# Statistics pass of the GroupNorm: two of the sixteen chunks of each image move from the Vector engine to the Scalar engine

A Trainium2 kernel in raw Bass, reviewed for correctness before it was run.

## The reference

~~~python
import numpy as np
import jax
import jax.numpy as jnp
def _softmax(x, axis=-1):
    return jax.nn.softmax(x, axis=axis)
def _gelu(x):
    return jax.nn.gelu(x, approximate=True)
def _silu(x):
    return jax.nn.silu(x)
def _sigmoid(x):
    return jax.nn.sigmoid(x)
def _layernorm(x, axis=-1, eps=1e-5):
    m = jnp.mean(x, axis=axis, keepdims=True)
    v = jnp.var(x, axis=axis, keepdims=True)
    return (x - m) / jnp.sqrt(v + eps)
def _scatter_add(tgt, idx, src, axis=0):
    return tgt.at[idx].add(src)
def _segment_sum(src, seg, n):
    return jax.ops.segment_sum(src, seg, n)
kernel_name = 'mk_conv_preact_d1_conv_nchw64_3bdc3f'
def setup_inputs(seed: int = 0):
    np.random.seed(seed)
    _w = jnp.asarray
    def _rec_inputs():
        import jax
        import jax.numpy as jnp
        _gk = jax.random.key(seed)
        x = -7.791e-05 + 0.5477 * jax.random.normal(jax.random.fold_in(_gk, 1), (16, 64, 256, 256), jnp.float32)
        return x
    x = _rec_inputs()
    def _L0_conv_setup():
        import jax, jax.numpy as jnp
        import numpy as np
        EPS = 0.001
        key = jax.random.key(seed)
        k1, k2 = jax.random.split(key)
        B, C, W, H = (16, 64, 256, 256)
        x = jax.random.normal(k1, (B, C, W, H), dtype=jnp.float32)
        keep = (jax.random.uniform(k2, (B, W, H)) < 0.3).astype(jnp.float32)
        x = x * keep[:, None, :, :]
        return {'x': x}
    _L0_conv_all = _L0_conv_setup()
    _L0_conv_in = {k: v for k, v in _L0_conv_all.items() if k in ()}
    del _L0_conv_all
    return {
        "x": x,
    }
def reference(x):
    import jax
    import jax.numpy as jnp
    def _L0_conv_ref(x):
        import jax, jax.numpy as jnp
        import numpy as np
        EPS = 0.001
        B, C, W, H = x.shape
        x1 = x.sum(axis=1)
        m = x1 != 0
        mf = m.astype(x.dtype)
        n = mf.sum(axis=(1, 2))
        Nmax = n.max()
        pad = Nmax - n
        total = (B * Nmax).astype(x.dtype)
        x00 = x[:, :, 0, 0]
        sum_c = jnp.einsum('bcwh,bwh->c', x, mf) + jnp.einsum('bc,b->c', x00, pad)
        mean = sum_c / total
        d = x - mean[None, :, None, None]
        var = (jnp.einsum('bcwh,bwh->c', d * d, mf) + jnp.einsum('bc,b->c', (x00 - mean[None, :]) ** 2, pad)) / total
        inv = 1.0 / jnp.sqrt(var + EPS)
        xn = x * inv[None, :, None, None]
        out = jnp.where(m[:, None, :, :], xn, x)
        has_pad = (pad > 0)[:, None]
        out = out.at[:, :, 0, 0].set(jnp.where(has_pad, x00 * inv[None, :], out[:, :, 0, 0]))
        return out
    def _gn(v, G=32, eps=1e-5):
        B_, C_, H_, W_ = v.shape
        g = v.reshape(B_, G, C_ // G, H_, W_)
        m = jnp.mean(g, axis=(2, 3, 4), keepdims=True)
        s = jnp.var(g, axis=(2, 3, 4), keepdims=True)
        return ((g - m) / jnp.sqrt(s + eps)).reshape(v.shape)
    def _ln_c(v, eps=1e-6):
        m = jnp.mean(v, axis=1, keepdims=True)
        s = jnp.var(v, axis=1, keepdims=True)
        return (v - m) / jnp.sqrt(s + eps)
    def _ln_t(v, eps=1e-5):
        m = jnp.mean(v, axis=-1, keepdims=True)
        s = jnp.var(v, axis=-1, keepdims=True)
        return (v - m) / jnp.sqrt(s + eps)
    def _to_tokens(v):
        B_, C_, H_, W_ = v.shape
        return v.reshape(B_, C_, H_ * W_).transpose(0, 2, 1)
    def _from_tokens(t, like):
        B_, C_, H_, W_ = like.shape
        return t.transpose(0, 2, 1).reshape(B_, C_, H_, W_)
    x = x + _L0_conv_ref(_gn(x))
    return x
_drawn_inputs = setup_inputs
def setup_inputs(seed=0):
    import zlib
    import numpy as np
    out = dict(_drawn_inputs(seed))
    spreads = {}
    factors = {}
    for name, (base, spread) in spreads.items():
        noise = np.random.default_rng([zlib.crc32(name.encode()), seed]).standard_normal(out[name].shape)
        drawn = base * np.exp(spread * noise) if base else spread * noise
        out[name] = jnp.asarray(drawn.astype(out[name].dtype))
    for name, factor in factors.items():
        out[name] = (out[name] * factor).astype(out[name].dtype)
    return out
~~~

## The kernel before

This version passed the check below.

~~~python
from contextlib import ExitStack
import concourse.bass as bass
from concourse import mybir
ALU = mybir.AluOpType
ACT = mybir.ActivationFunctionType
F32 = mybir.dt.float32
BF16 = mybir.dt.bfloat16
U8 = mybir.dt.uint8
I32 = mybir.dt.int32
AX_X = mybir.AxisListType.X
P = 128
GROUPS = 32
GN_EPS = 1e-5
BN_EPS = 1e-3
RING = 16
SPARE = 6
SUB_BLOCKS = 2
G_BUFS = 4
MASK_LAG = 3
LEAD = 2
def norm_conv_kernel(nc: bass.Bass, x: bass.AP, out: bass.AP):
    B, C, W, H = x.shape
    HALVES = P // C
    N = W * H // HALVES
    BLOCKS = P // HALVES
    BLK = N // BLOCKS
    CHUNK = N // RING
    SUB = SUB_BLOCKS * BLK
    CHUNK_BLOCKS = CHUNK // BLK
    CHUNK_SUBS = CHUNK // SUB
    IMAGE_SUBS = N // SUB
    HALF_SUBS = IMAGE_SUBS // 2
    GROUP_P = P // GROUPS
    TILES = B * IMAGE_SUBS
    CONSTS = 11
    STORES = [B] * (RING - SPARE) + [B - 1] * SPARE + [1] * SPARE
    STATS = 6
    assert 2 * C == P and IMAGE_SUBS % G_BUFS == 0 and BLK <= 512 and CHUNK_SUBS * RING == IMAGE_SUBS and B >= 4 and LEAD <= CHUNK_SUBS
    x_rows = x.rearrange("b c w h -> b (c w h)").rearrange("b (p n) -> b p n", p=P)
    out_rows = out.rearrange("b c w h -> b (c w h)").rearrange("b (p n) -> b p n", p=P)
    ctx = ExitStack()
    with ctx:
        def sb(name, shape, dt=F32):
            return ctx.enter_context(nc.sbuf_tensor(name, shape, dt))
        def psum(name, shape):
            return ctx.enter_context(nc.psum_tensor(name, shape, F32))
        def sem(name):
            return ctx.enter_context(nc.semaphore(name))
        slots = sb("slots", [P, RING + SPARE, CHUNK])
        g = sb("g", [P, G_BUFS, SUB])
        nonzero = sb("nonzero", [P, B, BLK], U8)
        stats = sb("stats", [P, RING, CHUNK_BLOCKS * STATS])
        mean_var = sb("mean_var", [P, 2])
        ch_stats = sb("ch_stats", [P, 2, B])
        ch_mean = ch_stats[:, 0, :]
        ch_var = ch_stats[:, 1, :]
        group_mean = sb("group_mean", [P, B])
        group_rstd = sb("group_rstd", [P, B])
        dev = sb("dev", [P, B])
        work_a = sb("work_a", [P, B])
        work_b = sb("work_b", [P, B])
        group_var = sb("group_var", [P, B])
        group_std = sb("group_std", [P, B])
        col = sb("col", [P, 8])
        bn_mean, bn_sum, n_max, bn_var, bn_std, bn_w, bn_inv, inv_total = (col[:, i:i + 1] for i in range(8))
        n_part = sb("n_part", [P, B])
        carrier = sb("carrier", [P, 1])[:, :]
        n_row = sb("n_row", [P, 1])[:, :]
        left_out = sb("left_out", [1, 1], I32)
        parity = sb("parity", [P, HALVES, C])
        band = sb("band", [P, 2 * P])
        group_avg = sb("group_avg", [P, P])
        chan_avg = sb("chan_avg", [P, P])
        ones = sb("ones", [P, P])
        eps = sb("eps", [P, 2])
        first_x = sb("first_x", [P, B])
        first_g = sb("first_g", [P, B])
        first_m = sb("first_m", [P, B])
        first_out = sb("first_out", [P, B])
        pad = sb("pad", [P, B])
        has_pad = sb("has_pad", [P, B])
        tile_sums = sb("tile_sums", [P, 2])
        tile_acc = sb("tile_acc", [P, 1])[:, :]
        tile_x = slots[:, 0, 0:SUB]
        tile_y = slots[:, 1, 0:SUB]
        tile_c = slots[:, 2, 0:SUB]
        image_mask = slots[:, 3, :].bitcast(BF16)[:, 0:BLK]
        first_mask = sb("first_mask", [P, B], BF16)
        SPREAD_SLOTS = range(4, 4 + -(-BLOCKS * P * 2 // (CHUNK * 4)))
        spread = slots[:, SPREAD_SLOTS[0]:SPREAD_SLOTS[-1] + 1, :].rearrange("p s n -> p (s n)") \
            .bitcast(BF16)[:, 0:BLOCKS * P]
        pos_sum = [psum(f"pos_sum{i}", [P, BLK]) for i in range(2)]
        small_ps = psum("small_ps", [P, B])
        mask_ps = psum("mask_ps", [P, SUB_BLOCKS, 512])
        consts_ready = sem("consts_ready")
        band_ready = sem("band_ready")
        aggregated = sem("aggregated")
        kept = sem("kept")
        loaded = [sem(f"loaded{s}") for s in range(RING + SPARE)]
        stored = [sem(f"stored{s}") for s in range(RING + SPARE)]
        chunk_summed = sem("chunk_summed")
        dve_step = sem("dve_step")
        small_in = sem("small_in")
        small_out = sem("small_out")
        sqrt_in = sem("sqrt_in")
        sqrt_out = sem("sqrt_out")
        g_ready = sem("g_ready")
        g_summed = sem("g_summed")
        out_ready = sem("out_ready")
        mask_done = sem("mask_done")
        flag_ready = sem("flag_ready")
        spread_ready = sem("spread_ready")
        first_loaded = sem("first_loaded")
        first_spread = sem("first_spread")
        mask_given = sem("mask_given")
        first_done = sem("first_done")
        first_stored = sem("first_stored")
        tile_loaded = sem("tile_loaded")
        tile_mask = sem("tile_mask")
        tile_step = sem("tile_step")
        tile_used = sem("tile_used")
        tile_out = sem("tile_out")
        tile_stored = sem("tile_stored")
        def column_slot(o_is_first, o_is_second, c):
            if o_is_first:
                return c
            if o_is_second:
                return RING + c if c < SPARE else c - SPARE
            return (c - SPARE) % RING
        def columns(c):
            return slice(c * CHUNK, (c + 1) * CHUNK)
        def load(sp, b, c, s):
            sp.dma_start(slots[:, s, :], x_rows[b, :, columns(c)]).then_inc(loaded[s], 16)
        block = ctx.enter_context(nc.Block())
        @block.sync
        def _(sp):
            for c in range(RING):
                load(sp, 0, c, c)
            with sp.Fori(1, B) as b:
                for c in range(RING):
                    sp.wait_ge(chunk_summed, b * RING + (c + 1 - RING))
                    load(sp, b, c, c)
            for c in range(RING):
                s = column_slot(False, True, c)
                if c >= SPARE:
                    sp.wait_ge(stored[s], 16)
                load(sp, 0, c, s)
            with sp.Fori(1, B - 1) as b:
                for c in range(RING):
                    s = column_slot(False, False, c)
                    sp.wait_ge(stored[s], b * 16 + (16 if c >= SPARE else 0))
                    load(sp, b, c, s)
            for s in range(RING + SPARE):
                sp.wait_ge(stored[s], STORES[s] * 16)
            sp.wait_ge(flag_ready, 1)
            any_left_out = sp.value_load(left_out[0:1, 0:1], min_val=0, max_val=B * W * H)
            with sp.If(any_left_out > 0):
                with nc.allow_non_contiguous_dma("the first position of every channel"):
                    sp.dma_start(first_x[:, :], x_rows.rearrange("b p n -> p b n")[:, :, 0]).then_inc(first_loaded, 16)
                for sweep in range(2):
                    with sp.Fori(0, B) as b:
                        with sp.Fori(0, IMAGE_SUBS) as t:
                            sp.wait_ge(tile_used, b * IMAGE_SUBS + t + (sweep * TILES + 1))
                            sp.dma_start(tile_x, x_rows[b, :, bass.ds(t * SUB, SUB)]).then_inc(tile_loaded, 16)
                sp.sem_inc(tile_stored, 16)
                with sp.Fori(0, B) as b:
                    with sp.Fori(0, IMAGE_SUBS) as t:
                        sp.wait_ge(tile_used, b * IMAGE_SUBS + t + (2 * TILES + 1))
                        sp.dma_start(tile_x, x_rows[b, :, bass.ds(t * SUB, SUB)]).then_inc(tile_loaded, 16)
                        sp.wait_ge(tile_out, b * IMAGE_SUBS + t + 1)
                        sp.dma_start(out_rows[b, :, bass.ds(t * SUB, SUB)], tile_y).then_inc(tile_stored, 16)
                sp.wait_ge(tile_stored, (TILES + 1) * 16)
                sp.wait_ge(first_done, 1)
                with nc.allow_non_contiguous_dma("the first position of every channel"):
                    sp.dma_start(out_rows.rearrange("b p n -> p b n")[0:P:HALVES, :, 0],
                                 first_out[0:P:HALVES, :]).then_inc(first_stored, 16)
                sp.wait_ge(first_stored, 16)
            sp.nop()
        @block.gpsimd
        def _(pool):
            pool.memset(ones[:, :], 1.0).then_inc(consts_ready, 1)
            pool.memset(parity[:, :, :], 1.0).then_inc(consts_ready, 1)
            pool.memset(group_avg[:, :], 1.0 / GROUP_P).then_inc(consts_ready, 1)
            pool.memset(chan_avg[:, :], 1.0 / (HALVES * B)).then_inc(consts_ready, 1)
            pool.memset(eps[:, 0:1], GN_EPS).then_inc(consts_ready, 1)
            pool.memset(eps[:, 1:2], BN_EPS).then_inc(consts_ready, 1)
            pool.wait_ge(consts_ready, 6)
            pool.affine_select(out=parity[:, :, :], in_=parity[:, :, :], compare_op=ALU.is_equal, fill=0.0, base=0,
                               pattern=[[-1, HALVES], [-HALVES, C]], channel_multiplier=1).then_inc(consts_ready, 1)
            for base, step in ((0, 1), (None, -1)):
                for t, width in ((group_avg, GROUP_P), (chan_avg, HALVES)):
                    v = t[:, :].rearrange("p (i j) -> p i j", j=width)
                    pool.affine_select(out=v, in_=v, compare_op=ALU.is_ge, fill=0.0,
                                       base=width - 1 if base is None else base,
                                       pattern=[[-width * step, P // width], [0, width]],
                                       channel_multiplier=step).then_inc(consts_ready, 1)
                if step == 1:
                    pool.wait_ge(consts_ready, 9)
            pool.wait_ge(flag_ready, 1)
            any_left_out = pool.value_load(left_out[0:1, 0:1], min_val=0, max_val=B * W * H)
            with pool.If(any_left_out > 0):
                for s in SPREAD_SLOTS:
                    pool.wait_ge(stored[s], STORES[s] * 16)
                v = spread.rearrange("q (k c h) -> q k c h", c=C, h=HALVES)
                pool.memset(spread, 1.0).then_inc(spread_ready, 1)
                pool.wait_ge(spread_ready, 1)
                pool.affine_select(out=v, in_=v, compare_op=ALU.is_equal, fill=0.0, base=0,
                                   pattern=[[-HALVES, BLOCKS], [0, C], [-1, HALVES]],
                                   channel_multiplier=1).then_inc(spread_ready, 1)
            pool.nop()
        @block.scalar
        def _(act):
            act.wait_ge(consts_ready, CONSTS)
            act.wait_ge(small_out, 2)
            nc.scalar.activation(group_std[:, :], small_ps[:, :], ACT.Sqrt, bias=eps[:, 0:1]).then_inc(sqrt_out, 1)
            act.wait_ge(small_out, 4)
            nc.scalar.activation(bn_std, small_ps[:, 0:1], ACT.Sqrt, bias=eps[:, 1:2]).then_inc(sqrt_out, 1)
            def store(b, o, c, s):
                act.wait_ge(out_ready, o * IMAGE_SUBS + (c + 1) * CHUNK_SUBS)
                act.dma_start(out_rows[b, :, columns(c)], slots[:, s, :]).then_inc(stored[s], 16)
            for c in range(RING):
                store(B - 1, 0, c, column_slot(True, False, c))
            for c in range(RING):
                store(0, 1, c, column_slot(False, True, c))
            with act.Fori(1, B - 1) as b:
                for c in range(RING):
                    store(b, b + 1, c, column_slot(False, False, c))
            act.wait_ge(flag_ready, 1)
            any_left_out = act.value_load(left_out[0:1, 0:1], min_val=0, max_val=B * W * H)
            with act.If(any_left_out > 0):
                act.wait_ge(sqrt_in, 1)
                nc.scalar.activation(bn_std, bn_var, ACT.Sqrt).then_inc(sqrt_out, 1)
            act.nop()
        @block.tensor
        def _(pe):
            def small(n, lhsT, rhs, width):
                pe.wait_ge(small_in, n)
                nc.tensor.matmul(small_ps[:, 0:width], lhsT, rhs, start=True, stop=True).then_inc(small_out, 1)
            pe.wait_ge(consts_ready, CONSTS)
            small(1, group_avg[:, :], ch_mean, B)
            small(2, group_avg[:, :], work_b[:, :], B)
            small(3, chan_avg[:, :], bn_sum, 1)
            small(4, chan_avg[:, :], bn_sum, 1)
            def sum_image(o, first):
                for s in range(IMAGE_SUBS):
                    half = s // HALF_SUBS
                    if s % HALF_SUBS == 0 and not first:
                        pe.wait_ge(mask_done, o * 2 + (half - 1))
                    pe.wait_ge(g_ready, o * IMAGE_SUBS + (s + 1))
                    for j in range(SUB_BLOCKS):
                        k = s * SUB_BLOCKS + j
                        last = nc.tensor.matmul(pos_sum[half][:, :], band[:, P - HALVES * k:2 * P - HALVES * k],
                                                g[:, s % G_BUFS, j * BLK:(j + 1) * BLK],
                                                start=(s % HALF_SUBS == 0 and j == 0),
                                                stop=(s % HALF_SUBS == HALF_SUBS - 1 and j == SUB_BLOCKS - 1))
                    last.then_inc(g_summed, 1)
            pe.wait_ge(band_ready, 2)
            sum_image(0, True)
            with pe.Fori(1, B) as o:
                sum_image(o, False)
            small(5, ones[:, :], n_row, 1)
            pe.wait_ge(flag_ready, 1)
            any_left_out = pe.value_load(left_out[0:1, 0:1], min_val=0, max_val=B * W * H)
            with pe.If(any_left_out > 0):
                pe.wait_ge(spread_ready, 2)
                pe.wait_ge(mask_given, 1)
                nc.tensor.matmul(mask_ps[:, 0, 0:B], spread[:, 0:P], first_mask[:, :],
                                 start=True, stop=True).then_inc(first_spread, 1)
                small(6, ones[:, :], n_part[:, :], B)
                for sweep in range(3):
                    with pe.Fori(0, B) as b:
                        with pe.Fori(0, IMAGE_SUBS) as t:
                            pe.wait_ge(mask_given, b + (sweep * B + 2))
                            pe.wait_ge(tile_used, b * IMAGE_SUBS + t + (sweep * TILES + 1))
                            for j in range(SUB_BLOCKS):
                                last = nc.tensor.matmul(mask_ps[:, j, 0:BLK],
                                                        spread[:, bass.ds(t * (SUB_BLOCKS * P) + j * P, P)],
                                                        image_mask, start=True, stop=True)
                            last.then_inc(tile_mask, 1)
                    if sweep < 2:
                        small(7 + sweep, chan_avg[:, :], bn_sum, 1)
            pe.nop()
        def general_vector(dve, link, give, rsqrt_column):
            even = band[:, P:P + 1]
            nc.vector.tensor_copy(first_mask[:, :], nonzero[:, :, 0]).then_inc(mask_given, 1)
            dve.wait_ge(first_spread, 1)
            link(nc.vector.tensor_copy(first_m[:, :], mask_ps[:, 0, 0:B]))
            give(6)
            link(nc.vector.tensor_reduce(n_max, small_ps[:, :], AX_X, ALU.max))
            link(nc.vector.tensor_scalar(pad[:, :], small_ps[:, :], -1.0, n_max, ALU.mult, ALU.add))
            link(nc.vector.tensor_scalar(has_pad[:, :], pad[:, :], 0.0, None, ALU.is_gt))
            link(nc.vector.tensor_scalar(pad[:, :], pad[:, :], even, None, ALU.mult))
            link(nc.vector.tensor_scalar(inv_total, n_max, float(B), 1.0, ALU.mult, ALU.max))
            link(nc.vector.reciprocal(inv_total, inv_total))
            dve.wait_ge(first_loaded, 16)
            link(nc.vector.tensor_tensor(first_g[:, :], first_x[:, :], group_mean[:, :], ALU.subtract))
            link(nc.vector.tensor_tensor(first_g[:, :], first_g[:, :], group_rstd[:, :], ALU.mult))
            ops = [0]
            def sweep(n, tile_steps, done):
                with dve.Fori(0, B) as b:
                    nc.vector.tensor_copy(image_mask, nonzero[:, b, :]).then_inc(mask_given, 1)
                    with dve.Fori(0, IMAGE_SUBS) as t:
                        i = dve.snap(b * IMAGE_SUBS + t)
                        dve.wait_ge(tile_loaded, i * 16 + (n * TILES + 1) * 16)
                        dve.wait_ge(tile_mask, i + (n * TILES + 1))
                        if n == 2:
                            dve.wait_ge(tile_stored, (i + 1) * 16)
                        todo = tile_steps(b)
                        for k, step in enumerate(todo):
                            step().then_inc(tile_step, 1)
                            dve.wait_ge(tile_step, i * len(todo) + (ops[0] + k + 1))
                        for s in done:
                            dve.sem_inc(s, 1)
                ops[0] += TILES * len(todo)
            x_t = tile_x.rearrange("p (k j) -> p k j", k=SUB_BLOCKS)
            a_t, b_t, c_t, y_t = (v.rearrange("p (k j) -> p k j", k=SUB_BLOCKS)
                                  for v in (g[:, 0, :], g[:, 1, :], tile_c, tile_y))
            m_t = mask_ps[:, :, 0:BLK]
            V = nc.vector
            def g_of(b):
                return lambda: V.tensor_scalar(a_t, x_t, group_mean[:, bass.ds(b, 1)], group_rstd[:, bass.ds(b, 1)],
                                               ALU.subtract, ALU.mult)
            link(V.memset(tile_sums[:, :], 0.0))
            dve.sem_inc(tile_used, 1)
            sweep(0, lambda b: [
                g_of(b),
                lambda: V.scalar_tensor_tensor(out=b_t, in0=a_t, scalar=1.0, in1=m_t, op0=ALU.mult, op1=ALU.mult,
                                               accum_out=tile_acc),
                lambda: V.tensor_tensor(tile_sums[:, 0:1], tile_sums[:, 0:1], tile_acc, ALU.add),
            ], [tile_used])
            link(V.tensor_tensor(work_a[:, :], pad[:, :], first_g[:, :], ALU.mult))
            link(V.tensor_reduce(bn_w, work_a[:, :], AX_X, ALU.add))
            give(7, V.tensor_tensor(bn_sum, bn_w, tile_sums[:, 0:1], ALU.add))
            link(V.tensor_scalar(bn_mean, small_ps[:, 0:1], float(HALVES * B), inv_total, ALU.mult, ALU.mult))
            sweep(1, lambda b: [
                g_of(b),
                lambda: V.tensor_scalar(b_t, a_t, bn_mean, None, ALU.subtract),
                lambda: V.tensor_tensor(a_t, b_t, m_t, ALU.mult),
                lambda: V.scalar_tensor_tensor(out=b_t, in0=a_t, scalar=1.0, in1=a_t, op0=ALU.mult, op1=ALU.mult,
                                               accum_out=tile_acc),
                lambda: V.tensor_tensor(tile_sums[:, 1:2], tile_sums[:, 1:2], tile_acc, ALU.add),
            ], [tile_used])
            link(V.tensor_scalar(work_a[:, :], first_g[:, :], bn_mean, None, ALU.subtract))
            link(V.tensor_tensor(work_a[:, :], work_a[:, :], work_a[:, :], ALU.mult))
            link(V.tensor_tensor(work_a[:, :], work_a[:, :], pad[:, :], ALU.mult))
            link(V.tensor_reduce(bn_w, work_a[:, :], AX_X, ALU.add))
            give(8, V.tensor_tensor(bn_sum, bn_w, tile_sums[:, 1:2], ALU.add))
            link(V.tensor_scalar(bn_var, small_ps[:, 0:1], float(HALVES * B), inv_total, ALU.mult, ALU.mult))
            link(V.tensor_scalar(bn_var, bn_var, BN_EPS, None, ALU.add))
            dve.sem_inc(sqrt_in, 1)
            dve.wait_ge(sqrt_out, 3)
            link(V.tensor_scalar(bn_var, bn_var, -0.5, None, ALU.mult))
            rsqrt_column(bn_inv, bn_var, bn_std, bn_w)
            link(V.tensor_tensor(first_m[:, :], first_m[:, :], has_pad[:, :], ALU.max))
            link(V.tensor_scalar(work_a[:, :], first_m[:, :], -1.0, 1.0, ALU.mult, ALU.add))
            link(V.scalar_tensor_tensor(out=work_a[:, :], in0=first_m[:, :], scalar=bn_inv, in1=work_a[:, :],
                                        op0=ALU.mult, op1=ALU.add))
            link(V.tensor_tensor(first_g[:, :], first_g[:, :], work_a[:, :], ALU.mult))
            V.tensor_tensor(first_out[:, :], first_g[:, :], first_x[:, :], ALU.add).then_inc(first_done, 1)
            sweep(2, lambda b: [
                g_of(b),
                lambda: V.tensor_scalar(b_t, m_t, -1.0, 1.0, ALU.mult, ALU.add),
                lambda: V.scalar_tensor_tensor(out=c_t, in0=m_t, scalar=bn_inv, in1=b_t, op0=ALU.mult, op1=ALU.add),
                lambda: V.tensor_tensor(b_t, a_t, c_t, ALU.mult),
                lambda: V.tensor_tensor(y_t, b_t, x_t, ALU.add),
            ], [tile_used, tile_out])
        @block.vector
        def _(dve):
            steps = [0]
            def note(ins):
                steps[0] += 1
                ins.then_inc(dve_step, 1)
            def link(ins):
                note(ins)
                dve.wait_ge(dve_step, steps[0])
            def give(n, ins=None, meanwhile=()):
                if ins is None:
                    dve.sem_inc(small_in, 1)
                else:
                    ins.then_inc(small_in, 1)
                for step in meanwhile:
                    step()
                dve.wait_ge(small_out, n)
            def rsqrt_column(out_, half_var, std, t):
                link(nc.vector.reciprocal(out_, std))
                link(nc.vector.tensor_scalar(t, half_var, out_, out_, ALU.mult, ALU.mult))
                link(nc.vector.tensor_scalar(out_, t, 1.5, out_, ALU.add, ALU.mult))
            nc.vector.memset(band[:, :], 0.0).then_inc(band_ready, 1)
            dve.wait_ge(band_ready, 1)
            dve.wait_ge(consts_ready, CONSTS)
            nc.vector.tensor_reduce(band[:, P:P + HALVES], parity[:, :, :], AX_X, ALU.add).then_inc(band_ready, 1)
            with dve.Fori(0, B) as b:
                for c in range(RING):
                    dve.wait_ge(loaded[c], (b + 1) * 16)
                    for k in range(CHUNK_BLOCKS):
                        last = nc.vector.bn_stats(stats[:, c, k * STATS:(k + 1) * STATS],
                                                  slots[:, c, k * BLK:(k + 1) * BLK])
                    last.then_inc(chunk_summed, 1)
                dve.wait_ge(chunk_summed, (b + 1) * RING)
                nc.vector.memset(carrier, 0.0)
                nc.vector.bn_aggr(mean_var[:, :], stats.rearrange("p c s -> p (c s)")).then_inc(aggregated, 1)
                dve.wait_ge(aggregated, b + 1)
                nc.vector.tensor_copy(ch_stats[:, :, b], mean_var[:, :]).then_inc(kept, 1)
            dve.wait_ge(kept, B)
            def product_with_sum(out_, a, b, total):
                return nc.vector.scalar_tensor_tensor(out=out_, in0=a, scalar=1.0, in1=b, op0=ALU.mult,
                                                      op1=ALU.mult, accum_out=total)
            def normalise(b, o, s, slot, loads, first):
                if s % CHUNK_SUBS == 0:
                    dve.wait_ge(loaded[slot], loads * 16)
                if not first or s >= G_BUFS:
                    dve.wait_ge(g_summed, o * IMAGE_SUBS + (s + 1 - G_BUFS))
                    dve.wait_ge(out_ready, o * IMAGE_SUBS + (s + 1 - G_BUFS))
                nc.vector.tensor_scalar(g[:, s % G_BUFS, :], sub_tile(slot, s), group_mean[:, bass.ds(b, 1)],
                                        group_rstd[:, bass.ds(b, 1)], ALU.subtract, ALU.mult).then_inc(g_ready, 1)
            def add_residual(o, s, slot):
                dve.wait_ge(g_ready, o * IMAGE_SUBS + (s + 1))
                nc.vector.scalar_tensor_tensor(out=sub_tile(slot, s), in0=g[:, s % G_BUFS, :], scalar=bn_inv,
                                               in1=sub_tile(slot, s), op0=ALU.mult, op1=ALU.add).then_inc(out_ready, 1)
            def take_mask(b, o, half):
                dve.wait_ge(g_summed, o * IMAGE_SUBS + (half + 1) * HALF_SUBS)
                rows = slice(half * (P // 2), (half + 1) * (P // 2))
                nc.vector.tensor_scalar(nonzero[rows, b, :], pos_sum[half][rows, :], 0.0, 0.0, ALU.not_equal, ALU.add,
                                        accum_out=n_part[rows, bass.ds(b, 1)]).then_inc(mask_done, 1)
            def sub_tile(slot, s):
                h = s % CHUNK_SUBS
                return slots[:, slot, h * SUB:(h + 1) * SUB]
            dve.sem_inc(small_in, 1)
            dve.wait_ge(small_out, 1)
            note(nc.vector.tensor_copy(group_mean[:, :], small_ps[:, :]))
            link(nc.vector.tensor_tensor(dev[:, :], ch_mean, small_ps[:, :], ALU.subtract))
            link(nc.vector.tensor_tensor(work_a[:, :], dev[:, :], dev[:, :], ALU.mult))
            give(2, nc.vector.tensor_tensor(work_b[:, :], work_a[:, :], ch_var, ALU.add))
            dve.wait_ge(sqrt_out, 1)
            note(nc.vector.tensor_scalar(group_var[:, :], small_ps[:, :], GN_EPS, None, ALU.add))
            link(nc.vector.reciprocal(group_rstd[:, :], group_std[:, :]))
            link(nc.vector.scalar_tensor_tensor(out=work_a[:, :], in0=group_rstd[:, :], scalar=-0.5,
                                                in1=group_rstd[:, :], op0=ALU.mult, op1=ALU.mult))
            link(nc.vector.tensor_tensor(work_a[:, :], work_a[:, :], group_var[:, :], ALU.mult))
            link(nc.vector.scalar_tensor_tensor(out=group_rstd[:, :], in0=work_a[:, :], scalar=1.5,
                                                in1=group_rstd[:, :], op0=ALU.add, op1=ALU.mult))
            give(3, product_with_sum(dev[:, :], dev[:, :], group_rstd[:, :], bn_sum), meanwhile=[
                lambda: link(nc.vector.tensor_tensor(work_a[:, :], group_rstd[:, :], group_rstd[:, :], ALU.mult)),
                lambda: note(product_with_sum(work_a[:, :], work_a[:, :], ch_var, bn_w)),
                lambda: normalise(B - 1, 0, 0, 0, B, True),
            ])
            link(nc.vector.tensor_scalar(dev[:, :], dev[:, :], small_ps[:, 0:1], None, ALU.subtract))
            link(product_with_sum(work_b[:, :], dev[:, :], dev[:, :], bn_sum))
            give(4, nc.vector.tensor_tensor(bn_sum, bn_sum, bn_w, ALU.add), meanwhile=[
                lambda: normalise(B - 1, 0, 1, 0, B, True),
            ])
            dve.wait_ge(sqrt_out, 2)
            note(nc.vector.tensor_scalar(bn_var, small_ps[:, 0:1], BN_EPS, -0.5, ALU.add, ALU.mult))
            rsqrt_column(bn_inv, bn_var, bn_std, bn_w)
            def image(b, o, b_before, where, loads, slot_before):
                for s in range(LEAD if b_before is None else 0, IMAGE_SUBS):
                    normalise(b, o, s, where(s // CHUNK_SUBS), loads(s // CHUNK_SUBS), b_before is None)
                    if s >= LEAD:
                        add_residual(o, s - LEAD, where((s - LEAD) // CHUNK_SUBS))
                    else:
                        add_residual(o - 1, IMAGE_SUBS - LEAD + s, slot_before)
                    if s == MASK_LAG and b_before is not None:
                        take_mask(b_before, o - 1, 1)
                    if s == HALF_SUBS + MASK_LAG:
                        take_mask(b, o, 0)
            image(B - 1, 0, None, lambda c: column_slot(True, False, c), lambda c: B, None)
            image(0, 1, B - 1, lambda c: column_slot(False, True, c),
                  lambda c: 1 if c < SPARE else B + 1, column_slot(True, False, RING - 1))
            assert column_slot(False, True, RING - 1) == column_slot(False, False, RING - 1)
            with dve.Fori(1, B - 1) as b:
                image(b, b + 1, b - 1, lambda c: column_slot(False, False, c),
                      lambda c: b + (B + 1 if c >= SPARE else B), column_slot(False, False, RING - 1))
            for s in range(IMAGE_SUBS - LEAD, IMAGE_SUBS):
                add_residual(B - 1, s, column_slot(False, False, RING - 1))
            take_mask(B - 2, B - 1, 1)
            dve.wait_ge(mask_done, 2 * B)
            give(5, nc.vector.tensor_reduce(n_row, n_part[:, :], AX_X, ALU.add))
            nc.vector.tensor_scalar(left_out[0:1, 0:1], small_ps[0:1, 0:1], -1.0, float(B * W * H),
                                    ALU.mult, ALU.add).then_inc(flag_ready, 1)
            dve.wait_ge(flag_ready, 1)
            any_left_out = dve.value_load(left_out[0:1, 0:1], min_val=0, max_val=B * W * H)
            with dve.If(any_left_out > 0):
                general_vector(dve, link, give, rsqrt_column)
            dve.nop()
def kernel(x):
    import numpy as _np
    import concourse.bacc as _bacc
    from concourse.bass_utils import run_bass_kernel_spmd as _run
    nc = _bacc.Bacc("TRN2", target_bir_lowering=False, num_devices=1)
    a = _np.ascontiguousarray(x)
    x_dram = nc.dram_tensor("in_x_dram", a.shape, mybir.dt.from_np(a.dtype), kind="ExternalInput").ap()
    out_dram = nc.dram_tensor("out_0_dram", a.shape, F32, kind="ExternalOutput").ap()
    norm_conv_kernel(nc, x_dram, out_dram)
    r = _run(nc, [{"in_x_dram": a}], core_ids=[0])
    return r.results[0]["out_0_dram"]
~~~

## The change

The first sweep over x is limited by `bn_stats` on the Vector engine while the Scalar engine sits idle. The change gives chunks 5 and 11 of every image to the Scalar engine. It sums x − shift and (x − shift)² through `accum_out`, with the mean of an early block as the shift so that the variance does not cancel. The Vector engine turns those sums into (count, mean, M2) triples placed after its own `bn_stats` output, so one `bn_aggr` still gives the image's mean and variance.

~~~diff
--- before.py
+++ after.py
@@ -12,8 +12,9 @@
 GROUPS = 32
 GN_EPS = 1e-5
 BN_EPS = 1e-3
 RING = 16
+ACT_CHUNKS = (5, 11)
 SPARE = 6
 SUB_BLOCKS = 2
 G_BUFS = 4
 MASK_LAG = 3
@@ -33,8 +34,9 @@
     GROUP_P = P // GROUPS
     TILES = B * IMAGE_SUBS
     CONSTS = 11
     STORES = [B] * (RING - SPARE) + [B - 1] * SPARE + [1] * SPARE
+    DVE_CHUNKS = [c for c in range(RING) if c not in ACT_CHUNKS]
     STATS = 6
     assert 2 * C == P and IMAGE_SUBS % G_BUFS == 0 and BLK <= 512 and CHUNK_SUBS * RING == IMAGE_SUBS and B >= 4 and LEAD <= CHUNK_SUBS
     x_rows = x.rearrange("b c w h -> b (c w h)").rearrange("b (p n) -> b p n", p=P)
     out_rows = out.rearrange("b c w h -> b (c w h)").rearrange("b (p n) -> b p n", p=P)
@@ -48,9 +50,15 @@
             return ctx.enter_context(nc.semaphore(name))
         slots = sb("slots", [P, RING + SPARE, CHUNK])
         g = sb("g", [P, G_BUFS, SUB])
         nonzero = sb("nonzero", [P, B, BLK], U8)
-        stats = sb("stats", [P, RING, CHUNK_BLOCKS * STATS])
+        DVE_STATS = len(DVE_CHUNKS) * CHUNK_BLOCKS * STATS
+        stats = sb("stats", [P, DVE_STATS + len(ACT_CHUNKS) * 3])
+        act_stats = stats[:, DVE_STATS:].rearrange("p (a s) -> p a s", s=3)
+        shift = stats[:, 1:2]
+        neg_shift = sb("neg_shift", [P, 1])[:, :]
+        act_sums = sb("act_sums", [P, 2, len(ACT_CHUNKS)])
+        act_mean_sq = sb("act_mean_sq", [P, len(ACT_CHUNKS)])
         mean_var = sb("mean_var", [P, 2])
         ch_stats = sb("ch_stats", [P, 2, B])
         ch_mean = ch_stats[:, 0, :]
         ch_var = ch_stats[:, 1, :]
@@ -80,8 +88,10 @@
         pad = sb("pad", [P, B])
         has_pad = sb("has_pad", [P, B])
         tile_sums = sb("tile_sums", [P, 2])
         tile_acc = sb("tile_acc", [P, 1])[:, :]
+        act_junk = g.rearrange("p (i u) n -> p i (u n)", i=2)
+        act_junk = [act_junk[:, i, 0:CHUNK] for i in range(2)]
         tile_x = slots[:, 0, 0:SUB]
         tile_y = slots[:, 1, 0:SUB]
         tile_c = slots[:, 2, 0:SUB]
         image_mask = slots[:, 3, :].bitcast(BF16)[:, 0:BLK]
@@ -98,8 +108,12 @@
         kept = sem("kept")
         loaded = [sem(f"loaded{s}") for s in range(RING + SPARE)]
         stored = [sem(f"stored{s}") for s in range(RING + SPARE)]
         chunk_summed = sem("chunk_summed")
+        shift_ready = sem("shift_ready")
+        act_summed = sem("act_summed")
+        act_squared = sem("act_squared")
+        act_taken = sem("act_taken")
         dve_step = sem("dve_step")
         small_in = sem("small_in")
         small_out = sem("small_out")
         sqrt_in = sem("sqrt_in")
@@ -137,9 +151,10 @@
             for c in range(RING):
                 load(sp, 0, c, c)
             with sp.Fori(1, B) as b:
                 for c in range(RING):
-                    sp.wait_ge(chunk_summed, b * RING + (c + 1 - RING))
+                    by, mine = (act_summed, ACT_CHUNKS) if c in ACT_CHUNKS else (chunk_summed, DVE_CHUNKS)
+                    sp.wait_ge(by, b * len(mine) + (mine.index(c) + 1 - len(mine)))
                     load(sp, b, c, c)
             for c in range(RING):
                 s = column_slot(False, True, c)
                 if c >= SPARE:
@@ -209,8 +224,17 @@
                                    channel_multiplier=1).then_inc(spread_ready, 1)
             pool.nop()
         @block.scalar
         def _(act):
+            with act.Fori(0, B) as b:
+                act.wait_ge(act_taken, b + 1)
+                act.wait_ge(shift_ready, b + 1)
+                for a, c in enumerate(ACT_CHUNKS):
+                    act.wait_ge(loaded[c], (b + 1) * 16)
+                    for i, func in enumerate((ACT.Identity, ACT.Square)):
+                        last = nc.scalar.activation(act_junk[i], slots[:, c, :], func, bias=neg_shift,
+                                                    accum_out=act_sums[:, i, a:a + 1])
+                    last.then_inc(act_summed, 1)
             act.wait_ge(consts_ready, CONSTS)
             act.wait_ge(small_out, 2)
             nc.scalar.activation(group_std[:, :], small_ps[:, :], ACT.Sqrt, bias=eps[:, 0:1]).then_inc(sqrt_out, 1)
             act.wait_ge(small_out, 4)
@@ -388,18 +412,35 @@
             nc.vector.memset(band[:, :], 0.0).then_inc(band_ready, 1)
             dve.wait_ge(band_ready, 1)
             dve.wait_ge(consts_ready, CONSTS)
             nc.vector.tensor_reduce(band[:, P:P + HALVES], parity[:, :, :], AX_X, ALU.add).then_inc(band_ready, 1)
+            nc.vector.memset(act_stats[:, :, 0], float(CHUNK)).then_inc(band_ready, 1)
+            dve.sem_inc(act_taken, 1)
+            per_image = len(DVE_CHUNKS)
             with dve.Fori(0, B) as b:
-                for c in range(RING):
+                for i, c in enumerate(DVE_CHUNKS):
                     dve.wait_ge(loaded[c], (b + 1) * 16)
-                    for k in range(CHUNK_BLOCKS):
-                        last = nc.vector.bn_stats(stats[:, c, k * STATS:(k + 1) * STATS],
-                                                  slots[:, c, k * BLK:(k + 1) * BLK])
+                    for k in range(i * CHUNK_BLOCKS, (i + 1) * CHUNK_BLOCKS):
+                        block_x = slots[:, c, k % CHUNK_BLOCKS * BLK:(k % CHUNK_BLOCKS + 1) * BLK]
+                        last = nc.vector.bn_stats(stats[:, k * STATS:(k + 1) * STATS], block_x)
                     last.then_inc(chunk_summed, 1)
-                dve.wait_ge(chunk_summed, (b + 1) * RING)
+                    if i == 1:
+                        dve.wait_ge(chunk_summed, b * per_image + 1)
+                        nc.vector.tensor_scalar(neg_shift, shift, -1.0, None, ALU.mult).then_inc(shift_ready, 1)
+                    if i == per_image - 3:
+                        dve.wait_ge(act_summed, (b + 1) * len(ACT_CHUNKS))
+                        nc.vector.tensor_scalar(act_stats[:, :, 1], act_sums[:, 0, :], 1.0 / CHUNK, shift,
+                                                ALU.mult, ALU.add)
+                        nc.vector.tensor_tensor(act_mean_sq[:, :], act_sums[:, 0, :], act_sums[:, 0, :],
+                                                ALU.mult).then_inc(act_squared, 1)
+                    if i == per_image - 2:
+                        dve.wait_ge(act_squared, b + 1)
+                        nc.vector.scalar_tensor_tensor(out=act_stats[:, :, 2], in0=act_mean_sq[:, :],
+                                                       scalar=-1.0 / CHUNK, in1=act_sums[:, 1, :],
+                                                       op0=ALU.mult, op1=ALU.add).then_inc(act_taken, 1)
+                dve.wait_ge(chunk_summed, (b + 1) * per_image)
                 nc.vector.memset(carrier, 0.0)
-                nc.vector.bn_aggr(mean_var[:, :], stats.rearrange("p c s -> p (c s)")).then_inc(aggregated, 1)
+                nc.vector.bn_aggr(mean_var[:, :], stats[:, :]).then_inc(aggregated, 1)
                 dve.wait_ge(aggregated, b + 1)
                 nc.vector.tensor_copy(ch_stats[:, :, b], mean_var[:, :]).then_inc(kept, 1)
             dve.wait_ge(kept, B)
             def product_with_sum(out_, a, b, total):
~~~

## The check

The check is the build for the chip, then a run in the instruction-level simulator with its race detector on. The run must end, and the outputs must be finite and agree with the reference within bounds. The ways it can end:

A. it passes
B. a data race: two accesses to the same memory (SBUF, PSUM or DRAM) that nothing orders, a PSUM bank conflict among them
C. a semaphore race: a wait that different increments can meet, or an increment or clear that is not ordered with a wait and can change what the wait sees
D. deadlock or hang: instructions wait on each other for ever, whether the build finds the cycle, the simulator stops, or the run times out
E. NaN or inf turns up in an output or on the way
F. wrong values: finite, but they differ from the reference by more than the check allows
G. a read of memory that was never written or still holds another tile's data, or an access out of bounds
H. the build refuses the kernel: no space, an operand or instruction that the hardware rules do not allow, or a check of the builder such as low-precision accumulation
I. the chip stops the program with an error

## The review, before the run

With B=16, C=64 and 256×256 images, CHUNK=2048, BLK=512 and CHUNK_BLOCKS=4. `DVE_CHUNKS` has 14 entries, so `DVE_STATS` = 14·4·6 = 336 and `stats` has 342 columns, which is 57·6.

**Layout and uninitialised reads.** `k` runs over 0..55, so the `bn_stats` writes fill columns 0..335. In the tail, column 0 of each triple is set once by the memset to 2048. Columns 1 and 2 are written for every image. `bn_aggr` therefore reads no unwritten column. `shift = stats[:, 1:2]` is the even-element mean of chunk 0, block 0.

**Arithmetic.** The mean is Σ(x−s)/2048 + s. M2 is Σ(x−s)² − (Σ(x−s))²/2048, written as `act_mean_sq * (-1/CHUNK) + act_sums[:, 1]`. The shift is within a few hundredths of the chunk mean, so little cancels. The triples are sound if `bn_aggr` weights by count and its third field is count·variance. No supplied page states that, but 256-count and 2048-count triples then combine correctly.

**SP reload of slots.** For b=1, chunk 5 waits `act_summed` ≥ 2+0+1−2 = 1 and chunk 11 waits ≥ 2. DVE chunk index 0 waits `chunk_summed` ≥ 14+1−14 = 1. Each wait names the last reader of that slot. `act_summed` is on the Square, which follows the Identity on the same queue.

**`neg_shift`.** DVE writes it after `wait_ge(chunk_summed, b * per_image + 1)`. ACT reads it after `shift_ready` ≥ b+1. DVE overwrites it in the next image only after `act_summed` ≥ 2(b+1).

**`act_sums`.** DVE reads it after `act_summed` ≥ 2(b+1). ACT rewrites it after `act_taken` ≥ b+1. The `sem_inc` gives 1, and each image's final `scalar_tensor_tensor` adds one after the last read. The early firing of `sem_inc` harms nothing because nothing has been produced yet.

**Vector-side order.** The mean write carries no increment, and the M2 write increments only `act_taken`. Both are issued before chunk index 13's `bn_stats`. The wait `chunk_summed` ≥ 14(b+1) before `bn_aggr` therefore covers them. It covers the count memset too. `act_squared` ≥ b+1 orders `act_mean_sq`. The next image's overwrite of `stats` follows the `aggregated` wait.

**`band_ready`** now reaches 3 while PE waits for 2. All three increments come from DVE in program order, so 2 still means that `band` is complete.

**`g` as a scratch buffer.** ACT writes `act_junk` only in the statistics loop. DVE's first write to `g` comes after `act_summed` ≥ 32, and PE reads `g` only after that. Add-residual writes into slots 5 and 11 also follow ACT's last reads. `normalise` still waits on `loaded[5]` and `loaded[11]` itself before reading them.

**Deadlock.** ACT needs two early DVE chunks, the two loads and the previous image's `act_taken`. DVE asks for ACT's result at index 11, which is chunk 13. SP's loads up to there need only image b−1's sums. No cycle exists. ACT's later waits on `consts_ready` and `small_out` come after its loop, as DVE's matching steps for `small_out` do.

**Space and rules.** `slots` takes 176 KiB, `g` 16 KiB and `nonzero` 8 KiB, and `stats` shrinks. About 76 semaphores are used. The comprehension that rebinds `act_junk` evaluates fully before the name changes.

**Least trusted place.** The Identity for chunk 11 overwrites `act_junk[0]`, which the Identity for chunk 5 wrote, with no semaphore between them. The Squares do the same on `act_junk[1]`. The `loaded[11]` wait does not order them, because SP gated that load on the previous image. Both writes come from one in-order engine with another activation between them, and nothing reads the buffer. The Trainium skill's "VectorE: DVE Perf Modes" page names read-after-write as the unsafe same-engine case. The unchanged PE accumulation into `pos_sum` also rewrites one bank without waits. A detector that demanded semaphores even for same-engine overwrites would object here, which is the main remaining risk.

A 0.71, B 0.13, C 0.02, D 0.02, E 0.01, F 0.05, G 0.01, H 0.04, I 0.01.

Forecast: A

## The result

The version failed with a data race.

~~~text
RaceCondition: Single-core race (core 0)
WRITE(g) without proper synchronization with prior op WRITE(g) which is Activation instruction #1, but this WRITE is only synchronized with Activation instructions through #0.
Prior Instruction I-522 : ACT Activation wait:S[loaded5]>=R[Activation_tmp_519] out=[dt.float32@g_set:[[4096, 128], [1, 2048]], dt.float32@act_sums_set:[[4, 128], [1, 1]]] in=[dt.float32@slots_set+10240:[[45056, 128], [1, 2048]], dt.float32@neg_shift_set:[[1, 128], [1, 1]], 1, 0] func=ActivationFunctionType.Identity 
Current Instruction I-525 : ACT Activation wait:S[loaded11]>=R[Activation_tmp_519] out=[dt.float32@g_set:[[4096, 128], [1, 2048]], dt.float32@act_sums_set+1:[[4, 128], [1, 1]]] in=[dt.float32@slots_set+22528:[[45056, 128], [1, 2048]], dt.float32@neg_shift_set:[[1, 128], [1, 1]], 1, 0] func=ActivationFunctionType.Identity 
~~~

## The repair

A later version passed the same check. Against the failing version:

~~~diff
--- before.py
+++ after.py
@@ -229,6 +229,8 @@
                 act.wait_ge(act_taken, b + 1)
                 act.wait_ge(shift_ready, b + 1)
                 for a, c in enumerate(ACT_CHUNKS):
+                    if a:
+                        act.wait_ge(act_summed, b * len(ACT_CHUNKS) + a)
                     act.wait_ge(loaded[c], (b + 1) * 16)
                     for i, func in enumerate((ACT.Identity, ACT.Square)):
                         last = nc.scalar.activation(act_junk[i], slots[:, c, :], func, bias=neg_shift,
~~~

## Why

**The fault.** The scratch output of the ScalarE activations is reused inside one trip, and no wait between the two uses follows the earlier activation's completion.

`act_junk` splits `g` into two halves of 2048 fp32 (`G_BUFS` · `SUB` = 4 · 1024 = 4096 columns). The loop body writes them four times per trip:

- Identity of chunk 5 writes `act_junk[0]`.
- Square of chunk 5 writes `act_junk[1]`.
- Identity of chunk 11 writes `act_junk[0]`.
- Square of chunk 11 writes `act_junk[1]`.

The message names the first overwrite. I-522 reads `slots_set+10240`, and 5 · 2048 = 10240, so it is the Identity of chunk 5. I-525 reads `slots_set+22528`, and 11 · 2048 = 22528, so it is the Identity of chunk 11. Both write 2048 columns of `g` from its start, the same bytes.

**Why nothing orders them.** Before I-525, trip b = 0 has four waits.

- `act.wait_ge(act_taken, b + 1)` is met by `dve.sem_inc(act_taken, 1)`, before any activation.
- `act.wait_ge(shift_ready, b + 1)` is met by a VectorE instruction; the waits before it in that queue (`band_ready`, `consts_ready`, `loaded`, `chunk_summed`) follow no activation.
- `loaded[5]` and `loaded[11]` reach 16 from loads that SP issues for image 0 with no wait.

None of these follows an activation's completion. That fits "only synchronized with Activation instructions through #0", if #1 is the first activation; the message does not state its numbering.

Later trips repeat the pattern. For b ≥ 1, `act_taken` ≥ b+1 follows `act_summed` ≥ 2b, so earlier trips are ordered. The chunk 11 load also waited for `act_summed` ≥ 2b. Neither says anything about chunk 5 of the current trip. The detector asked for a wait even though both writers are on one engine.

**The repair.** For a = 1 the added line is `act.wait_ge(act_summed, b * len(ACT_CHUNKS) + a)`, that is `act_summed` ≥ 2b+1. Trips before it contributed 2b, so the missing one is the increment on the Square of chunk 5 in this trip. The increment sits on the Square, not on the Identity, but the Identity precedes it on the same engine, and the passing run shows that the detector accepts this as covering both. One line therefore closes the reported pair and the matching pair on `act_junk[1]`, which the failing run did not report.

At a = 0 no wait is needed, because `act_taken` already covers the previous trip. The new wait cannot hang, because its increment comes from an instruction earlier in the same queue.

It is a real ordering of the two writes, not a suppression of the check. The shift, the triples in `act_stats`, the SP reload counts and the `bn_aggr` input are unchanged by the repair and have nothing to do with the fault.

**Not settled.** The runs do not show whether the unordered writes would change any value. Nor do they show whether the detector would have reported the Square pair separately.

## On a chip

Probably only the checker objects. By the code, nothing reads `act_junk`, and VectorE waits for `act_summed` ≥ 32 in its last statistics trip before it first writes `g`, so the order of the scratch writes does not reach the output. The Trainium skill's "PSUM — Partial Sum Buffer" page calls ScalarE's queue strict FIFO; no run shown is on a chip.

## The review in hindsight

The review found the exact place and the exact pair. It wrote "with no semaphore between them" and ruled out the `loaded[11]` wait, then forecast A with 0.13 on B.

The step that went wrong is the weight put on "Both writes come from one in-order engine with another activation between them, and nothing reads the buffer." The sentence is true of the code, but the forecast rested on the detector accepting a same-engine overwrite whose contents are dead. The review named the opposite as its main remaining risk and still gave B 0.13. Support was taken from a skill page that names read-after-write, which describes the silicon and not the checker. The other support was the PE accumulation into `pos_sum`, which is a different engine and PSUM.

The passing kernel held a closer precedent. `nc.vector.memset(band[:, :], 0.0).then_inc(band_ready, 1)` is followed by `dve.wait_ge(band_ready, 1)` before the `tensor_reduce` into `band[:, P:P + HALVES]`. That reduce reads `parity`, not `band`, so the pair is a pure write after write on one engine, and it is given a semaphore. Counting four writes into two halves per trip, against no wait on an activation's own completion, would then have put more weight on B, although a wait in a passing kernel does not by itself show that the detector requires it.

The rest of the count work (reload waits, `act_taken`, `band_ready`) is consistent with the repaired version passing unchanged in those lines.

## What to carry to other kernels

When work moves to an engine and its main output goes to a scratch buffer, list every write to that buffer within one trip and across trips. For each overwrite, find a wait that follows the earlier writer's completion, or an explicit drain of that engine between the two. Program order on one engine did not satisfy the race detector here, even for values that nobody reads. Waits on loads or on another engine's progress count only if they themselves follow that completion.
